# A three-sublayer decoder kernel in raw Bass: time-mix attention, WKV cross-attention and gated FFN, with each batch's FFN interleaved into the next batch's attention

A Trainium2 kernel in raw Bass, reviewed for correctness before it was run.

## The reference

~~~python
import numpy as np
import jax
import jax.numpy as jnp
def _softmax(x, axis=-1):
    return jax.nn.softmax(x, axis=axis)
def _gelu(x):
    return jax.nn.gelu(x, approximate=True)
def _silu(x):
    return jax.nn.silu(x)
def _sigmoid(x):
    return jax.nn.sigmoid(x)
def _layernorm(x, axis=-1, eps=1e-05):
    m = jnp.mean(x, axis=axis, keepdims=True)
    v = jnp.var(x, axis=axis, keepdims=True)
    return (x - m) / jnp.sqrt(v + eps)
def _scatter_add(tgt, idx, src, axis=0):
    return tgt.at[idx].add(src)
def _segment_sum(src, seg, n):
    return jax.ops.segment_sum(src, seg, n)
kernel_name = 'mk_decoder_preln_d1_seqx_r4_e6a87b'
def setup_inputs(seed: int=0):
    np.random.seed(seed)
    _w = jnp.asarray
    def _rec_inputs():
        import jax
        import jax.numpy as jnp
        _rk = jax.random.key(seed)
        x = 0.0001212 + 1 * jax.random.normal(jax.random.fold_in(_rk, 1), (4, 512, 512), jnp.float32)
        _lenS = 512 - jax.random.randint(jax.random.fold_in(_rk, 7), (4,), 0, max(1, 512 // 4) + 1, jnp.int32)
        _lenS2 = 512 - jax.random.randint(jax.random.fold_in(_rk, 8), (4,), 0, max(1, 512 // 4) + 1, jnp.int32)
        _ctx_2048P = jax.random.normal(jax.random.fold_in(_rk, 11), (4, 16, 512), jnp.float32)
        _ctx_2048c = jax.random.dirichlet(jax.random.fold_in(_rk, 511), 0.3 * jnp.ones((16,), jnp.float32), (4, 512))
        _ctx_2048t = jnp.einsum('bsk,bkd->bsd', _ctx_2048c, _ctx_2048P)
        _ctx_2048t = _ctx_2048t * jax.lax.rsqrt(jnp.mean(jnp.square(_ctx_2048t)) + 1e-12) * 0.953939
        ctx_2048 = 0.000173663 + 1.0001 * (_ctx_2048t + 0.3 * jax.random.normal(jax.random.fold_in(_rk, 611), (4, 512, 512), jnp.float32))
        return (x, ctx_2048)
    x, ctx_2048 = _rec_inputs()
    def _L0_attn_setup():
        import jax, jax.numpy as jnp
        import numpy as np
        B, T, D = (4, 1024, 512)
        LAYER_ID, N_LAYERS = (0, 12)
        LN_EPS = 1e-05
        def _wkv(w, u, k, v):
            Bb, Tt, Dd = k.shape
            neg_ew = -jnp.exp(w)
            def step(carry, kv):
                aa, bb, pp = carry
                kt, vt = kv
                qt = jnp.maximum(pp, kt + u)
                e1 = jnp.exp(pp - qt)
                e2 = jnp.exp(kt + u - qt)
                out = (e1 * aa + e2 * vt) / (e1 * bb + e2)
                pp_new = jnp.maximum(pp + neg_ew, kt)
                f1 = jnp.exp(pp - pp_new)
                f2 = jnp.exp(kt - pp_new)
                return ((f1 * aa + f2 * vt, f1 * bb + f2, pp_new), out)
            init = (jnp.zeros((Bb, Dd), k.dtype), jnp.zeros((Bb, Dd), k.dtype), jnp.full((Bb, Dd), -1e+38, k.dtype))
            kT = jnp.swapaxes(k, 0, 1)
            vT = jnp.swapaxes(v, 0, 1)
            _, outT = jax.lax.scan(step, init, (kT, vT))
            return jnp.swapaxes(outT, 0, 1)
        key = jax.random.key(seed)
        ks = jax.random.split(key, 9)
        s = 0.02
        x = jax.random.normal(ks[0], (B, T, D), jnp.float32)
        Wk = jax.random.normal(ks[1], (D, D), jnp.float32) * s
        Wv = jax.random.normal(ks[2], (D, D), jnp.float32) * s
        Wr = jax.random.normal(ks[3], (D, D), jnp.float32) * s
        Wo = jax.random.normal(ks[4], (D, D), jnp.float32) * s
        tm_k = jax.random.uniform(ks[5], (1, 1, D), jnp.float32)
        tm_v = jax.random.uniform(ks[6], (1, 1, D), jnp.float32)
        tm_r = jax.random.uniform(ks[7], (1, 1, D), jnp.float32)
        ratio_0_to_1 = LAYER_ID / max(N_LAYERS - 1, 1)
        ratio_1_to_almost_0 = 1.0 - LAYER_ID / N_LAYERS
        i = jnp.arange(D, dtype=jnp.float32)
        time_decay = -5.0 + 8.0 * (i / (D - 1)) ** (0.7 + 1.3 * ratio_0_to_1)
        zigzag = (jnp.arange(D) % 3 - 1).astype(jnp.float32) * ratio_1_to_almost_0
        time_first = jnp.full((D,), jnp.log(jnp.float32(0.3))) + zigzag
        ln_g = jnp.ones((D,), jnp.float32)
        ln_b = jnp.zeros((D,), jnp.float32)
        return {'x': x, 'Wk': Wk, 'Wv': Wv, 'Wr': Wr, 'Wo': Wo, 'tm_k': tm_k, 'tm_v': tm_v, 'tm_r': tm_r, 'time_decay': time_decay, 'time_first': time_first, 'ln_g': ln_g, 'ln_b': ln_b}
    _L0_attn_all = _L0_attn_setup()
    _L0_attn_in = {k: v for k, v in _L0_attn_all.items() if k in ('Wk', 'Wv', 'Wr', 'Wo', 'tm_k', 'tm_v', 'tm_r', 'time_decay', 'time_first', 'ln_g', 'ln_b')}
    del _L0_attn_all
    def _L0_xattn_setup():
        import jax, jax.numpy as jnp
        import numpy as np
        B_DIM, T_DIM, C_DIM = (16, 256, 512)
        def _wkv(w, u, k, v):
            Bn, Tn, Cn = k.shape
            NEG_INF = jnp.float32(-1e+38)
            def step(carry, kv_t):
                p, q, o = carry
                kt, vt = kv_t
                no = jnp.maximum(o, u + kt)
                A = jnp.exp(o - no)
                E = jnp.exp(u + kt - no)
                y = (A * p + E * vt) / (A * q + E)
                no2 = jnp.maximum(w + o, kt)
                A2 = jnp.exp(w + o - no2)
                E2 = jnp.exp(kt - no2)
                return ((A2 * p + E2 * vt, A2 * q + E2, no2), y)
            init = (jnp.zeros((Bn, Cn), k.dtype), jnp.zeros((Bn, Cn), k.dtype), jnp.full((Bn, Cn), NEG_INF, k.dtype))
            kT = jnp.moveaxis(k, 1, 0)
            vT = jnp.moveaxis(v, 1, 0)
            _, yT = jax.lax.scan(step, init, (kT, vT))
            return jnp.moveaxis(yT, 0, 1)
        key = jax.random.key(seed)
        k1, k2, k3, k4 = jax.random.split(key, 4)
        w = -jnp.exp(jax.random.normal(k1, (C_DIM,), jnp.float32))
        u = jax.random.normal(k2, (C_DIM,), jnp.float32)
        k = jax.random.normal(k3, (B_DIM, T_DIM, C_DIM), jnp.float32)
        v = jax.random.normal(k4, (B_DIM, T_DIM, C_DIM), jnp.float32)
        return {'B': B_DIM, 'T': T_DIM, 'C': C_DIM, 'w': w, 'u': u, 'k': k, 'v': v}
    _L0_xattn_all = _L0_xattn_setup()
    _L0_xattn_in = {k: v for k, v in _L0_xattn_all.items() if k in ('w', 'u')}
    del _L0_xattn_all
    def _L0_ffn_setup():
        import jax, jax.numpy as jnp
        import numpy as np
        HIDDEN = 512
        INTER = 1408
        B, S = (2, 512)
        def _ternary(key, shape):
            return jax.random.randint(key, shape, -1, 2).astype(jnp.float32)
        key = jax.random.key(seed)
        ks = jax.random.split(key, 7)
        x = jax.random.normal(ks[0], (B, S, HIDDEN), dtype=jnp.float32)
        gate_w = _ternary(ks[1], (INTER, HIDDEN))
        up_w = _ternary(ks[2], (INTER, HIDDEN))
        down_w = _ternary(ks[3], (HIDDEN, INTER))
        gate_s = jax.random.uniform(ks[4], (INTER,), minval=0.01, maxval=0.1, dtype=jnp.float32)
        up_s = jax.random.uniform(ks[5], (INTER,), minval=0.01, maxval=0.1, dtype=jnp.float32)
        down_s = jax.random.uniform(ks[6], (HIDDEN,), minval=0.01, maxval=0.1, dtype=jnp.float32)
        return {'x': x, 'gate_w': gate_w, 'up_w': up_w, 'down_w': down_w, 'gate_s': gate_s, 'up_s': up_s, 'down_s': down_s}
    _L0_ffn_all = _L0_ffn_setup()
    _L0_ffn_in = {k: v for k, v in _L0_ffn_all.items() if k in ('gate_w', 'up_w', 'down_w', 'gate_s', 'up_s', 'down_s')}
    del _L0_ffn_all
    return {'x': x, 'ctx_2048': ctx_2048, 'L0_attn_Wk': _L0_attn_in['Wk'], 'L0_attn_Wv': _L0_attn_in['Wv'], 'L0_attn_Wr': _L0_attn_in['Wr'], 'L0_attn_Wo': _L0_attn_in['Wo'], 'L0_attn_tm_k': _L0_attn_in['tm_k'], 'L0_attn_tm_v': _L0_attn_in['tm_v'], 'L0_attn_tm_r': _L0_attn_in['tm_r'], 'L0_attn_time_decay': _L0_attn_in['time_decay'], 'L0_attn_time_first': _L0_attn_in['time_first'], 'L0_attn_ln_g': _L0_attn_in['ln_g'], 'L0_attn_ln_b': _L0_attn_in['ln_b'], 'L0_xattn_w': _L0_xattn_in['w'], 'L0_xattn_u': _L0_xattn_in['u'], 'L0_ffn_gate_w': _L0_ffn_in['gate_w'], 'L0_ffn_up_w': _L0_ffn_in['up_w'], 'L0_ffn_down_w': _L0_ffn_in['down_w'], 'L0_ffn_gate_s': _L0_ffn_in['gate_s'], 'L0_ffn_up_s': _L0_ffn_in['up_s'], 'L0_ffn_down_s': _L0_ffn_in['down_s']}
def reference(x, ctx_2048, L0_attn_Wk, L0_attn_Wv, L0_attn_Wr, L0_attn_Wo, L0_attn_tm_k, L0_attn_tm_v, L0_attn_tm_r, L0_attn_time_decay, L0_attn_time_first, L0_attn_ln_g, L0_attn_ln_b, L0_xattn_w, L0_xattn_u, L0_ffn_gate_w, L0_ffn_up_w, L0_ffn_down_w, L0_ffn_gate_s, L0_ffn_up_s, L0_ffn_down_s):
    import jax
    import jax.numpy as jnp
    def _L0_attn_ref(x, Wk, Wv, Wr, Wo, tm_k, tm_v, tm_r, time_decay, time_first, ln_g, ln_b):
        import jax, jax.numpy as jnp
        import numpy as np
        B, T, D = (4, 1024, 512)
        LAYER_ID, N_LAYERS = (0, 12)
        LN_EPS = 1e-05
        def _wkv(w, u, k, v):
            Bb, Tt, Dd = k.shape
            neg_ew = -jnp.exp(w)
            def step(carry, kv):
                aa, bb, pp = carry
                kt, vt = kv
                qt = jnp.maximum(pp, kt + u)
                e1 = jnp.exp(pp - qt)
                e2 = jnp.exp(kt + u - qt)
                out = (e1 * aa + e2 * vt) / (e1 * bb + e2)
                pp_new = jnp.maximum(pp + neg_ew, kt)
                f1 = jnp.exp(pp - pp_new)
                f2 = jnp.exp(kt - pp_new)
                return ((f1 * aa + f2 * vt, f1 * bb + f2, pp_new), out)
            init = (jnp.zeros((Bb, Dd), k.dtype), jnp.zeros((Bb, Dd), k.dtype), jnp.full((Bb, Dd), -1e+38, k.dtype))
            kT = jnp.swapaxes(k, 0, 1)
            vT = jnp.swapaxes(v, 0, 1)
            _, outT = jax.lax.scan(step, init, (kT, vT))
            return jnp.swapaxes(outT, 0, 1)
        xs = jnp.pad(x, ((0, 0), (1, 0), (0, 0)))[:, :-1, :]
        xk = x * tm_k + xs * (1.0 - tm_k)
        xv = x * tm_v + xs * (1.0 - tm_v)
        xr = x * tm_r + xs * (1.0 - tm_r)
        k = jnp.einsum('btd,ed->bte', xk, Wk)
        v = jnp.einsum('btd,ed->bte', xv, Wv)
        r = jax.nn.sigmoid(jnp.einsum('btd,ed->bte', xr, Wr))
        wkv = _wkv(time_decay, time_first, k, v)
        mu = jnp.mean(wkv, axis=-1, keepdims=True)
        var = jnp.mean(jnp.square(wkv - mu), axis=-1, keepdims=True)
        ln = (wkv - mu) * jax.lax.rsqrt(var + LN_EPS) * ln_g + ln_b
        rwkv = r * ln
        return jnp.einsum('btd,ed->bte', rwkv, Wo)
    def _L0_xattn_ref(B, T, C, w, u, k, v):
        import jax, jax.numpy as jnp
        import numpy as np
        B_DIM, T_DIM, C_DIM = (16, 256, 512)
        def _wkv(w, u, k, v):
            Bn, Tn, Cn = k.shape
            NEG_INF = jnp.float32(-1e+38)
            def step(carry, kv_t):
                p, q, o = carry
                kt, vt = kv_t
                no = jnp.maximum(o, u + kt)
                A = jnp.exp(o - no)
                E = jnp.exp(u + kt - no)
                y = (A * p + E * vt) / (A * q + E)
                no2 = jnp.maximum(w + o, kt)
                A2 = jnp.exp(w + o - no2)
                E2 = jnp.exp(kt - no2)
                return ((A2 * p + E2 * vt, A2 * q + E2, no2), y)
            init = (jnp.zeros((Bn, Cn), k.dtype), jnp.zeros((Bn, Cn), k.dtype), jnp.full((Bn, Cn), NEG_INF, k.dtype))
            kT = jnp.moveaxis(k, 1, 0)
            vT = jnp.moveaxis(v, 1, 0)
            _, yT = jax.lax.scan(step, init, (kT, vT))
            return jnp.moveaxis(yT, 0, 1)
        return _wkv(w, u, k, v)
    def _L0_ffn_ref(x, gate_w, up_w, down_w, gate_s, up_s, down_s):
        import jax, jax.numpy as jnp
        import numpy as np
        HIDDEN = 512
        INTER = 1408
        B, S = (2, 512)
        def _ternary(key, shape):
            return jax.random.randint(key, shape, -1, 2).astype(jnp.float32)
        b, s, h = x.shape
        xf = x.reshape(b * s, h)
        g = jnp.einsum('th,ih->ti', xf, gate_w) * gate_s
        u = jnp.einsum('th,ih->ti', xf, up_w) * up_s
        hdn = jax.nn.silu(g) * u
        out = jnp.einsum('ti,hi->th', hdn, down_w) * down_s
        return out.reshape(b, s, -1)
    x = x + _L0_attn_ref(_layernorm(x, axis=-1), L0_attn_Wk, L0_attn_Wv, L0_attn_Wr, L0_attn_Wo, L0_attn_tm_k, L0_attn_tm_v, L0_attn_tm_r, L0_attn_time_decay, L0_attn_time_first, L0_attn_ln_g, L0_attn_ln_b)
    x = x + _L0_xattn_ref(4, 512, 512, L0_xattn_w, L0_xattn_u, _layernorm(x, axis=-1), ctx_2048)
    x = x + _L0_ffn_ref(_layernorm(x, axis=-1), L0_ffn_gate_w, L0_ffn_up_w, L0_ffn_down_w, L0_ffn_gate_s, L0_ffn_up_s, L0_ffn_down_s)
    return x
_drawn_inputs = setup_inputs
def setup_inputs(seed=0):
    import zlib
    import numpy as np
    out = dict(_drawn_inputs(seed))
    spreads = {'L0_attn_ln_g': (1.0, 0.2), 'L0_attn_ln_b': (0.0, 0.364)}
    factors = {'L0_attn_time_decay': 200.0, 'L0_attn_time_first': 200.0}
    for name, (base, spread) in spreads.items():
        noise = np.random.default_rng([zlib.crc32(name.encode()), seed]).standard_normal(out[name].shape)
        drawn = base * np.exp(spread * noise) if base else spread * noise
        out[name] = jnp.asarray(drawn.astype(out[name].dtype))
    for name, factor in factors.items():
        out[name] = (out[name] * factor).astype(out[name].dtype)
    return out
~~~

## The kernel

A first version; none has passed the check yet.

The kernel keeps all weights in SBUF and runs four batches through LayerNorm, time-mix WKV attention, a second WKV over the context, and a ternary gated FFN. Both recurrences become `tensor_tensor_scan` calls along the free axis, with channels on partitions. Division is exp(-ln(den)) plus one Newton step. All engines follow the same step list, in which the 22 FFN units of batch b-1 are spread through the attention steps of batch b. Four PSUM banks rotate over 40 uses per batch, guarded by hand-counted semaphores.

~~~python
from contextlib import ExitStack
import concourse.bass as bass
from concourse import mybir
F32 = mybir.dt.float32
ALU = mybir.AluOpType
ACT = mybir.ActivationFunctionType
P = 128
EPS = 1e-5
LN2 = 0.6931471805599453
DEN_SHIFT = 31
EXP_SET = "natural_log_exp_and_others"
SILU_SET = "silu_and_others"
TM_K, TM_V, TM_R, DECAY, FIRST, LN_G, LN_B, XW, XU = range(9)
N_VEC = 9
def decoder_layer(nc, x, ctx_t, wk_t, wv_t, wr_t, wo_t, vecs_in, gate_t, up_t, down_t, ffn_scales, down_s, out):
    B, T, D = x.shape
    I = gate_t.shape[1]
    C = D // P
    TB = T // P
    NI = I // P
    HALF = T // 2
    HB = HALF // P
    NU = 2 * NI
    NB = 4
    USE_LN1, USE_R, USE_KV = 0, C, 2 * C
    USE_LN2, USE_BACK = 4 * C, 4 * C + TB
    USE_WO = USE_BACK + C
    USE_LN3 = USE_WO + TB
    USE_Y = USE_LN3 + C
    USE_LN4 = USE_Y + TB
    USES = USE_LN4 + C
    assert C == TB == NB and USES % NB == 0
    ctx = ExitStack()
    with ctx:
        def sb(name, *shape, dt=F32):
            return ctx.enter_context(nc.sbuf_tensor("t_" + name, [P, *shape], dt))
        wk, wv, wr, wo = (sb(n, C, D) for n in ("wk", "wv", "wr", "wo"))
        gate, up = sb("gate", C, I), sb("up", C, I)
        down = sb("down", NI, D)
        vecs = sb("vecs", N_VEC, C)
        fsc = sb("fsc", 2, NI)
        dsb = sb("dsb", D)
        ident = sb("ident", P)
        ramp = sb("ramp", T)
        mhalf = sb("mhalf", TB)
        den_bias = sb("den_bias", 1)
        ew, nw = sb("ew", C), sb("nw", C)
        half_g, half_b = sb("half_g", C), sb("half_b", C)
        neg_wp, bonus = sb("neg_wp", C), sb("bonus", C)
        keep, s_old, c_new = sb("keep", C), sb("s_old", C), sb("c_new", C)
        xres = sb("xres", TB, D)
        xf = sb("xf", TB, D)
        z = sb("z", TB, D)
        zt = sb("zt", C, T + 1)
        mixk = sb("mixk", C, T)
        mixv = sb("mixv", C, T)
        tanh_r = sb("tanh_r", C, T)
        z4 = sb("z4", C, T)
        slot = sb("slot", 2, 4, T)
        pmax = sb("pmax", T + 1)
        gap = sb("gap", T)
        inp = sb("inp", T)
        num_st, den_st = sb("num_st", T + 1), sb("den_st", T + 1)
        silu, h = sb("silu", 2, HALF), sb("h", 2, HALF)
        otile = sb("otile", 2, D)
        stats = sb("stats", TB, 6)
        mv = sb("mv", TB, 2)
        veps, rstd, nmr = sb("veps", TB), sb("rstd", TB), sb("nmr", TB)
        scrap = sb("scrap", 2)
        ctxt = mixv
        wkv = zt
        bank = [ctx.enter_context(nc.psum_tensor(f"bank{j}", [P, T], F32)) for j in range(NB)]
        gu = [ctx.enter_context(nc.psum_tensor(f"gu{j}", [P, 2, HALF], F32)) for j in range(2)]
        dacc = [ctx.enter_context(nc.psum_tensor(f"dacc{j}", [P, D], F32)) for j in range(HB)]
        per = {}
        def sem(name, count):
            s = ctx.enter_context(nc.semaphore(name))
            per[s.name] = count
            return s
        x_in, ctx_in = sem("x_in", 16), sem("ctx_in", 16)
        filled = sem("filled", USES)
        stat_done, aggr_done = sem("stat_done", 4 * TB), sem("aggr_done", 4 * TB)
        veps_done, rstd_done = sem("veps_done", 4), sem("rstd_done", 4)
        nmr_done = sem("nmr_done", 1)
        z_done = sem("z_done", 3 * TB)
        zn_done = sem("zn_done", TB)
        zt_done = sem("zt_done", C)
        diff_done = sem("diff_done", C)
        mix_done = sem("mix_done", 3 * C)
        tanh_done = sem("tanh_done", C)
        pmax_done, gap_done = sem("pmax_done", C), sem("gap_done", C)
        newv_done = sem("newv_done", C)
        arg_done, exp_done = sem("arg_done", 4 * C), sem("exp_done", 4 * C)
        ks_done, xexp_done = sem("ks_done", C), sem("xexp_done", 2 * C)
        one_done = sem("one_done", C)
        inp_done = sem("inp_done", 2 * C)
        scan_done = sem("scan_done", 4 * C)
        part_done = sem("part_done", 3 * C)
        num_done, den_done = sem("num_done", 2 * C), sem("den_done", 2 * C)
        log_done, rec_done = sem("log_done", 2 * C), sem("rec_done", 2 * C)
        refine_done = sem("refine_done", 4 * C)
        wkv_done = sem("wkv_done", 2 * C)
        lnt_done, rw_done = sem("lnt_done", C), sem("rw_done", C)
        x1_done, xf_done = sem("x1_done", TB), sem("xf_done", TB)
        z4_done = sem("z4_done", C)
        gu_filled = [sem(f"gu_filled{j}", NU // 2) for j in range(2)]
        silu_done, h_done, downed = sem("silu_done", NU), sem("h_done", NU), sem("downed", NU)
        oscaled = sem("oscaled", TB)
        o_done = sem("o_done", TB)
        stored = [sem(f"stored{j}", 16 * TB // 2) for j in range(2)]
        vec_in, fsc_in = sem("vec_in", 0), sem("fsc_in", 0)
        w_in = {n: sem(f"{n}_in", 0) for n in ("wr", "wk", "wv", "wo", "gate", "up", "down")}
        ident_done, const_done, pre_act, pre_dve = (
            sem("ident_done", 0), sem("const_done", 0), sem("pre_act", 0), sem("pre_dve", 0))
        def need(eng, s, b, k):
            v = b * per[s.name] + k
            if isinstance(v, int) and v <= 0:
                return
            eng.wait_ge(s, v)
        def need_filled(eng, b, n):
            need(eng, filled, b, n + 1)
        READ = [(zt_done, c) for c in range(C)] + [(tanh_done, c) for c in range(C)]
        for c in range(C):
            READ += [(gap_done, c), (newv_done, c)]
        READ += [(s, c) for s in (zn_done, lnt_done, x1_done, ks_done, xf_done, z4_done) for c in range(C)]
        assert len(READ) == USES
        def need_drained(eng, b, n):
            s, c = READ[n - NB]
            need(eng, s, b if n >= NB else b - 1, c + 1)
        A_STEPS = ["ln1", "mix", "r"]
        A_STEPS += ["front0"]
        for c in range(C):
            A_STEPS += [f"front{c + 1}"] * (c + 1 < C) + [f"back{c}", f"fin{c}"]
        A_STEPS += ["ln2", "wo", "ln3", "xfront0"]
        for c in range(C):
            A_STEPS += [f"xfront{c + 1}"] * (c + 1 < C) + [f"xback{c}", f"xfin{c}"]
        A_STEPS += ["y", "ln4"]
        AHEAD = {"mix": 1, "front1": 1, "fin0": 2, "fin1": 2, "fin2": 2, "fin3": 2, "wo": 1, "ln3": 1,
                 "xfront0": 1, "xfin0": 2, "xfin1": 2, "xfin2": 2, "xfin3": 2, "y": 1}
        assert sum(AHEAD.values()) == NU, sum(AHEAD.values())
        F_STEPS = []
        for u in range(NU):
            F_STEPS += [f"unit{u}"]
            if u % NI == 0 and u:
                F_STEPS += [f"out{u // NI - 1}"]
        F_STEPS += ["last", "out1"]
        def overlapped():
            steps, f = [], 0
            left = list(F_STEPS)
            for s in A_STEPS:
                for _ in range(AHEAD.get(s, 0)):
                    steps.append(left.pop(0))
                    while left and not left[0].startswith("unit"):
                        steps.append(left.pop(0))
                steps.append(s)
            assert not left
            return steps
        ORDER_AF = overlapped()
        def run(eng, step):
            for s in A_STEPS:
                step(s, 0, None)
            with eng.Fori(1, B) as b:
                for s in ORDER_AF:
                    step(s, b, b - 1)
            for s in F_STEPS:
                step(s, None, B - 1)
        block = ctx.enter_context(nc.Block())
        @block.sync
        def _(sp):
            sp.dma_start(vecs[:, :, :], vecs_in.rearrange("p (n c) -> p n c", c=C)).then_inc(vec_in, 16)
            def load_x(b):
                need(sp, xf_done, b, 0)
                src = x[b, :, :] if isinstance(b, int) else x[bass.ds(b, 1), :, :].rearrange("a t d -> (a t) d")
                sp.dma_start(xres[:, :, :], src.rearrange("(n p) d -> p n d", p=P)).then_inc(x_in, 16)
            def load_ctx(b):
                need_filled(sp, b, USE_KV + 2 * C - 1)
                src = ctx_t[b, :, :] if isinstance(b, int) else ctx_t[bass.ds(b, 1), :, :].rearrange("a d t -> (a d) t")
                sp.dma_start(ctxt[:, :, :], src.rearrange("(c p) t -> p c t", p=P)).then_inc(ctx_in, 16)
            load_x(0)
            for name, tile, src in (("wr", wr, wr_t), ("wk", wk, wk_t), ("wv", wv, wv_t), ("wo", wo, wo_t)):
                sp.dma_start(tile[:, :, :], src.rearrange("(c p) e -> p c e", p=P)).then_inc(w_in[name], 16)
            sp.dma_start(fsc[:, :, :], ffn_scales.rearrange("p (n i) -> p n i", i=NI)).then_inc(fsc_in, 16)
            sp.dma_start(dsb[:, :], down_s.to_broadcast([P, D])).then_inc(fsc_in, 16)
            for name, tile, src in (("gate", gate, gate_t), ("up", up, up_t)):
                sp.dma_start(tile[:, :, :], src.rearrange("(c p) i -> p c i", p=P)).then_inc(w_in[name], 16)
            sp.dma_start(down[:, :, :], down_t.rearrange("(i p) e -> p i e", p=P)).then_inc(w_in["down"], 16)
            def step(s, b, f):
                if s == "ln1" and not (isinstance(b, int) and b == 0):
                    load_x(b)
                if s == "back3":
                    load_ctx(b)
                if s.startswith("out"):
                    for j in range(HB):
                        n = int(s[3:]) * HB + j
                        need(sp, o_done, f, n + 1)
                        dst = out[f, :, :] if isinstance(f, int) else out[bass.ds(f, 1), :, :].rearrange("a t d -> (a t) d")
                        sp.dma_start(dst[n * P:(n + 1) * P, :], otile[:, n % 2, :]).then_inc(stored[n % 2], 16)
            run(sp, step)
            for j in range(2):
                sp.wait_ge(stored[j], B * per[stored[j].name])
        @block.gpsimd
        def _(pool):
            pool.memset(ident[:, :], 0.0).then_inc(ident_done, 1)
            pool.wait_ge(ident_done, 1)
            pool.affine_select(out=ident[:, :], in_=ident[:, :], compare_op=ALU.not_equal, fill=1.0,
                               base=0, pattern=[[-1, P]], channel_multiplier=1).then_inc(ident_done, 1)
            pool.memset(mhalf[:, :], -0.5).then_inc(ident_done, 1)
            pool.wait_ge(ident_done, 3)
            def step(s, b, f):
                if s in ("ln1", "ln2", "ln3", "ln4"):
                    k = int(s[2:])
                    need(pool, veps_done, b, k)
                    pool.tensor_tensor(rstd[:, :], veps[:, :], mhalf[:, :], ALU.pow).then_inc(rstd_done, 1)
            run(pool, step)
        @block.tensor
        def _(pe):
            pe.wait_ge(ident_done, 2)
            def turn(b, use, tiles):
                for m in range(NB):
                    need_drained(pe, b, use + m)
                    for k in range(NB):
                        last = pe.transpose(bank[m][:, k * P:(k + 1) * P], tiles(m, k), ident[:, :])
                    last.then_inc(filled, 1)
            def project(b, n, w, c, src):
                need_drained(pe, b, n)
                for k in range(C):
                    last = pe.matmul(bank[n % NB][:, :], w[:, k, c * P:(c + 1) * P], src[:, k, :],
                                     start=(k == 0), stop=(k == C - 1))
                last.then_inc(filled, 1)
            def down_unit(u, f):
                hf, i = divmod(u, NI)
                need(pe, h_done, f, u + 1)
                if i == 0:
                    need(pe, oscaled, f, hf * HB)
                for j in range(HB):
                    last = pe.matmul(dacc[j][:, :], h[:, u % 2, j * P:(j + 1) * P], down[:, i, :],
                                     start=(i == 0), stop=(i == NI - 1))
                last.then_inc(downed, 1)
            def step(s, b, f):
                first = isinstance(b, int) and b == 0
                if s == "ln1":
                    need(pe, z_done, b, TB)
                    turn(b, USE_LN1, lambda m, k: z[:, k, m * P:(m + 1) * P])
                elif s == "r":
                    if first:
                        pe.wait_ge(w_in["wr"], 16)
                    need(pe, mix_done, b, 3 * C)
                    for c in range(C):
                        project(b, USE_R + c, wr, c, z)
                elif s.startswith("front"):
                    c = int(s[5:])
                    if first and c == 0:
                        pe.wait_ge(w_in["wk"], 16)
                    project(b, USE_KV + 2 * c, wk, c, mixk)
                    if first and c == 0:
                        pe.wait_ge(w_in["wv"], 16)
                    project(b, USE_KV + 2 * c + 1, wv, c, mixv)
                elif s == "ln2":
                    need(pe, wkv_done, b, C)
                    turn(b, USE_LN2, lambda m, k: wkv[:, k, 1 + m * P:1 + (m + 1) * P])
                    need(pe, zn_done, b, TB)
                    turn(b, USE_BACK, lambda m, k: z[:, k, m * P:(m + 1) * P])
                elif s == "wo":
                    if first:
                        pe.wait_ge(w_in["wo"], 16)
                    need(pe, rw_done, b, C)
                    for m in range(TB):
                        need_drained(pe, b, USE_WO + m)
                        for k in range(C):
                            last = pe.matmul(bank[m][:, :], mixk[:, k, m * P:(m + 1) * P], wo[:, k, :],
                                             start=(k == 0), stop=(k == C - 1))
                        last.then_inc(filled, 1)
                elif s == "ln3":
                    need(pe, z_done, b, 2 * TB)
                    turn(b, USE_LN3, lambda m, k: z[:, k, m * P:(m + 1) * P])
                elif s == "y":
                    need(pe, wkv_done, b, 2 * C)
                    turn(b, USE_Y, lambda m, k: wkv[:, k, 1 + m * P:1 + (m + 1) * P])
                elif s == "ln4":
                    need(pe, z_done, b, 3 * TB)
                    turn(b, USE_LN4, lambda m, k: z[:, k, m * P:(m + 1) * P])
                elif s.startswith("unit"):
                    u = int(s[4:])
                    hf, i = divmod(u, NI)
                    if u == 0:
                        need(pe, z4_done, f, C)
                        pe.wait_ge(w_in["gate"], 16)
                        pe.wait_ge(w_in["up"], 16)
                        pe.wait_ge(w_in["down"], 16)
                    if u >= 2:
                        need(pe, h_done, f, u - 1)
                    for side, w in enumerate((gate, up)):
                        for k in range(C):
                            last = pe.matmul(gu[u % 2][:, side, :], w[:, k, i * P:(i + 1) * P],
                                             z4[:, k, hf * HALF:(hf + 1) * HALF], start=(k == 0), stop=(k == C - 1))
                    last.then_inc(gu_filled[u % 2], 1)
                    if u:
                        down_unit(u - 1, f)
                elif s == "last":
                    down_unit(NU - 1, f)
            run(pe, step)
        @block.scalar
        def _(act):
            act.preload_act_table_set(EXP_SET)
            act.wait_ge(vec_in, 16)
            act.wait_ge(pre_dve, 1)
            act.activation(ew[:, :], ew[:, :], ACT.Exp).then_inc(pre_act, 1)
            act.activation(keep[:, :], keep[:, :], ACT.Exp).then_inc(pre_act, 1)
            act.activation(s_old[:, :], s_old[:, :], ACT.Exp, scale=-1.0).then_inc(pre_act, 1)
            act.wait_ge(fsc_in, 32)
            def step(s, b, f):
                if s == "ln1":
                    for c in range(C):
                        need_filled(act, b, USE_LN1 + c)
                        act.activation(zt[:, c, 1:], bank[c][:, :], ACT.Copy).then_inc(zt_done, 1)
                elif s == "r":
                    act.preload_act_table_set(SILU_SET)
                    for c in range(C):
                        need_filled(act, b, USE_R + c)
                        act.activation(tanh_r[:, c, :], bank[c][:, :], ACT.Tanh, scale=0.5).then_inc(tanh_done, 1)
                elif s.startswith("front"):
                    c = int(s[5:])
                    act.preload_act_table_set(EXP_SET)
                    for m, sign in enumerate((-1.0, 1.0, 1.0, -1.0)):
                        need(act, arg_done, b, 4 * c + m + 1)
                        act.activation(slot[:, c % 2, m, :], slot[:, c % 2, m, :], ACT.Exp, scale=sign).then_inc(exp_done, 1)
                elif s.startswith("back"):
                    c = int(s[4:])
                    act.preload_act_table_set(EXP_SET)
                    need(act, den_done, b, c + 1)
                    act.activation(slot[:, c % 2, 1, :], slot[:, c % 2, 0, :], ACT.Ln, scale=2.0 ** -DEN_SHIFT).then_inc(log_done, 1)
                    need(act, log_done, b, c + 1)
                    act.activation(slot[:, c % 2, 1, :], slot[:, c % 2, 1, :], ACT.Exp, scale=-1.0,
                                   bias=den_bias[:, :]).then_inc(rec_done, 1)
                elif s == "ln2":
                    need(act, nmr_done, b, 1)
                    for t in range(TB):
                        need_filled(act, b, USE_LN2 + t)
                        act.activation(z[:, t, :], bank[t][:, :], ACT.Identity, scale=rstd[:, t:t + 1],
                                       bias=nmr[:, t:t + 1]).then_inc(zn_done, 1)
                    for c in range(C):
                        need_filled(act, b, USE_BACK + c)
                        act.activation(mixk[:, c, :], bank[c][:, :], ACT.Identity, scale=half_g[:, c:c + 1],
                                       bias=half_b[:, c:c + 1]).then_inc(lnt_done, 1)
                elif s.startswith("xfront"):
                    c = int(s[6:])
                    act.preload_act_table_set(EXP_SET)
                    need(act, ks_done, b, c + 1)
                    act.activation(slot[:, c % 2, 1, 1:], slot[:, c % 2, 0, 1:], ACT.Exp, bias=c_new[:, c:c + 1]).then_inc(xexp_done, 1)
                    act.activation(slot[:, c % 2, 3, :], slot[:, c % 2, 0, :], ACT.Exp).then_inc(xexp_done, 1)
                elif s.startswith("xback"):
                    c = int(s[5:])
                    act.preload_act_table_set(EXP_SET)
                    need(act, den_done, b, C + c + 1)
                    act.activation(slot[:, c % 2, 1, :], slot[:, c % 2, 3, :], ACT.Ln).then_inc(log_done, 1)
                    need(act, log_done, b, C + c + 1)
                    act.activation(slot[:, c % 2, 1, :], slot[:, c % 2, 1, :], ACT.Exp, scale=-1.0).then_inc(rec_done, 1)
                elif s == "ln4":
                    for c in range(C):
                        need_filled(act, b, USE_LN4 + c)
                        act.activation(z4[:, c, :], bank[c][:, :], ACT.Copy).then_inc(z4_done, 1)
                elif s.startswith("unit"):
                    u = int(s[4:])
                    act.preload_act_table_set(SILU_SET)
                    need(act, gu_filled[u % 2], f, u // 2 + 1)
                    act.activation(silu[:, u % 2, :], gu[u % 2][:, 0, :], ACT.Silu,
                                   scale=fsc[:, 0, u % NI:u % NI + 1]).then_inc(silu_done, 1)
            run(act, step)
        @block.vector
        def _(dve):
            dve.memset(zt[:, :, 0:1], 0.0)
            dve.memset(pmax[:, 0:1], -1e38)
            dve.memset(num_st[:, 0:1], 0.0)
            dve.memset(den_st[:, 0:1], 0.0)
            dve.memset(scrap[:, :], 0.0)
            dve.memset(gap[:, :], 1.0)
            dve.memset(den_bias[:, :], -DEN_SHIFT * LN2).then_inc(const_done, 1)
            dve.wait_ge(const_done, 1)
            dve.tensor_tensor_scan(ramp[:, :], gap[:, :], gap[:, :], -1.0, ALU.add, ALU.mult).then_inc(const_done, 1)
            dve.wait_ge(vec_in, 16)
            dve.tensor_scalar(neg_wp[:, :], vecs[:, XW, :], 0.0, -1.0, ALU.max, ALU.mult).then_inc(const_done, 1)
            dve.tensor_scalar(keep[:, :], vecs[:, XW, :], 0.0, None, ALU.min).then_inc(const_done, 1)
            dve.wait_ge(const_done, 4)
            dve.tensor_tensor(bonus[:, :], vecs[:, XU, :], neg_wp[:, :], ALU.subtract).then_inc(const_done, 1)
            dve.wait_ge(const_done, 5)
            dve.tensor_scalar(ew[:, :], vecs[:, DECAY, :], 88.0, None, ALU.min)
            dve.tensor_scalar(c_new[:, :], bonus[:, :], 0.0, None, ALU.min)
            dve.tensor_scalar(half_g[:, :], vecs[:, LN_G, :], 0.5, None, ALU.mult)
            dve.tensor_scalar(half_b[:, :], vecs[:, LN_B, :], 0.5, None, ALU.mult)
            dve.tensor_scalar(s_old[:, :], bonus[:, :], 0.0, None, ALU.max).then_inc(pre_dve, 1)
            dve.wait_ge(pre_act, 3)
            dve.tensor_scalar(nw[:, :], ew[:, :], -1.0, None, ALU.mult).then_inc(const_done, 1)
            dve.wait_ge(const_done, 6)
            dve.wait_ge(fsc_in, 32)
            def normalise_stats(b, k, tile, ready):
                for t in range(TB):
                    ready(t)
                    dve.bn_stats(stats[:, t, :], tile(t)).then_inc(stat_done, 1)
                need(dve, stat_done, b, (k + 1) * TB)
                dve.memset(scrap[:, 0:1], 0.0)
                for t in range(TB):
                    dve.bn_aggr(mv[:, t, :], stats[:, t, :]).then_inc(aggr_done, 1)
                need(dve, aggr_done, b, (k + 1) * TB)
                dve.tensor_scalar(veps[:, :], mv[:, :, 1], EPS, None, ALU.add).then_inc(veps_done, 1)
                need(dve, rstd_done, b, k + 1)
            def normalise(b, k, src):
                for t in range(TB):
                    dve.tensor_scalar(z[:, t, :], src[:, t, :], mv[:, t, 0:1], rstd[:, t:t + 1],
                                      ALU.subtract, ALU.mult).then_inc(z_done, 1)
            def refine(b, c, r, num, den):
                sl = slot[:, c % 2]
                need(dve, rec_done, b, r + 1)
                dve.tensor_tensor(sl[:, den, :], sl[:, den, :], sl[:, 1, :], ALU.mult).then_inc(refine_done, 1)
                dve.tensor_tensor(sl[:, num, :], sl[:, num, :], sl[:, 1, :], ALU.mult).then_inc(refine_done, 1)
                need(dve, refine_done, b, 2 * r + 2)
                dve.scalar_tensor_tensor(out=wkv[:, c, 1:], in0=sl[:, den, :], scalar=2.0, in1=sl[:, num, :],
                                         op0=ALU.subtract, op1=ALU.mult, reverse0=True).then_inc(wkv_done, 1)
            def step(s, b, f):
                if s == "ln1":
                    need(dve, x_in, b, 16)
                    normalise_stats(b, 0, lambda t: xres[:, t, :], lambda t: None)
                    need_filled(dve, b - 1, USE_LN4 + C - 1)
                    normalise(b, 0, xres)
                elif s == "mix":
                    need(dve, zt_done, b, C)
                    for c in range(C):
                        step_up = slot[:, c % 2, 0, :]
                        if c >= 2:
                            need(dve, mix_done, b, 3 * (c - 1))
                        dve.tensor_tensor(step_up, zt[:, c, 1:], zt[:, c, 0:T], ALU.subtract).then_inc(diff_done, 1)
                        need(dve, diff_done, b, c + 1)
                        for tm, dst in ((TM_R, z), (TM_K, mixk), (TM_V, mixv)):
                            dve.scalar_tensor_tensor(out=dst[:, c, :], in0=step_up, scalar=vecs[:, tm, c:c + 1],
                                                     in1=zt[:, c, 0:T], op0=ALU.mult, op1=ALU.add).then_inc(mix_done, 1)
                elif s.startswith("front"):
                    c = int(s[5:])
                    sl = slot[:, c % 2]
                    kb, k = bank[(USE_KV + 2 * c) % NB], USE_KV + 2 * c
                    need_filled(dve, b, k)
                    dve.tensor_tensor_scan(pmax[:, 1:], nw[:, c:c + 1].to_broadcast([P, T]), kb[:, :], -1e38,
                                           ALU.add, ALU.max).then_inc(pmax_done, 1)
                    need(dve, pmax_done, b, c + 1)
                    dve.tensor_tensor(gap[:, :], pmax[:, 0:T], kb[:, :], ALU.subtract).then_inc(gap_done, 1)
                    need(dve, gap_done, b, c + 1)
                    first = vecs[:, FIRST, c:c + 1]
                    dve.tensor_scalar(sl[:, 0, :], gap[:, :], nw[:, c:c + 1], 0.0, ALU.add, ALU.max).then_inc(arg_done, 1)
                    dve.tensor_scalar(sl[:, 1, :], gap[:, :], ew[:, c:c + 1], None, ALU.min).then_inc(arg_done, 1)
                    dve.tensor_scalar(sl[:, 2, :], gap[:, :], first, 0.0, ALU.subtract, ALU.min).then_inc(arg_done, 1)
                    dve.tensor_scalar(sl[:, 3, :], gap[:, :], first, 0.0, ALU.subtract, ALU.max).then_inc(arg_done, 1)
                elif s.startswith("back"):
                    c = int(s[4:])
                    sl = slot[:, c % 2]
                    n = USE_KV + 2 * c + 1
                    vb = bank[n % NB]
                    need_filled(dve, b, n)
                    need(dve, exp_done, b, 4 * c + 1)
                    dve.tensor_tensor(inp[:, :], sl[:, 0, :], vb[:, :], ALU.mult).then_inc(inp_done, 1)
                    need(dve, exp_done, b, 4 * c + 2)
                    dve.tensor_tensor_scan(den_st[:, 1:], sl[:, 1, :], sl[:, 0, :], 0.0, ALU.mult, ALU.add).then_inc(scan_done, 1)
                    need(dve, inp_done, b, c + 1)
                    dve.tensor_tensor_scan(num_st[:, 1:], sl[:, 1, :], inp[:, :], 0.0, ALU.mult, ALU.add).then_inc(scan_done, 1)
                    need(dve, exp_done, b, 4 * c + 4)
                    dve.tensor_tensor(gap[:, :], sl[:, 3, :], vb[:, :], ALU.mult).then_inc(newv_done, 1)
                    need(dve, scan_done, b, 2 * c + 2)
                    dve.tensor_tensor(sl[:, 0, :], sl[:, 2, :], den_st[:, 0:T], ALU.mult).then_inc(part_done, 1)
                    dve.tensor_tensor(sl[:, 2, :], sl[:, 2, :], num_st[:, 0:T], ALU.mult).then_inc(part_done, 1)
                    need(dve, part_done, b, 2 * c + 1)
                    dve.tensor_tensor(sl[:, 0, :], sl[:, 0, :], sl[:, 3, :], ALU.add).then_inc(den_done, 1)
                    need(dve, part_done, b, 2 * c + 2)
                    need(dve, newv_done, b, c + 1)
                    dve.tensor_tensor(sl[:, 2, :], sl[:, 2, :], gap[:, :], ALU.add).then_inc(num_done, 1)
                elif s.startswith("fin"):
                    c = int(s[3:])
                    need(dve, num_done, b, c + 1)
                    refine(b, c, c, 2, 0)
                elif s == "ln2":
                    normalise_stats(b, 1, lambda t: bank[t][:, :], lambda t: need_filled(dve, b, USE_LN2 + t))
                    dve.scalar_tensor_tensor(out=nmr[:, :], in0=mv[:, :, 0], scalar=-1.0, in1=rstd[:, :],
                                             op0=ALU.mult, op1=ALU.mult).then_inc(nmr_done, 1)
                    for c in range(C):
                        need(dve, lnt_done, b, c + 1)
                        dve.scalar_tensor_tensor(out=mixk[:, c, :], in0=tanh_r[:, c, :], scalar=1.0, in1=mixk[:, c, :],
                                                 op0=ALU.add, op1=ALU.mult).then_inc(rw_done, 1)
                elif s == "wo":
                    for t in range(TB):
                        need_filled(dve, b, USE_WO + t)
                        dve.tensor_tensor(xres[:, t, :], bank[t][:, :], xres[:, t, :], ALU.add).then_inc(x1_done, 1)
                elif s == "ln3":
                    normalise_stats(b, 2, lambda t: xres[:, t, :], lambda t: need(dve, x1_done, b, t + 1))
                    normalise(b, 2, xres)
                elif s.startswith("xfront"):
                    c = int(s[6:])
                    n = USE_LN3 + c
                    need_filled(dve, b, n)
                    dve.memset(slot[:, c % 2, 1, 0:1], 1.0).then_inc(one_done, 1)
                    dve.scalar_tensor_tensor(out=slot[:, c % 2, 0, :], in0=ramp[:, :], scalar=neg_wp[:, c:c + 1],
                                             in1=bank[n % NB][:, :], op0=ALU.mult, op1=ALU.add).then_inc(ks_done, 1)
                elif s.startswith("xback"):
                    c = int(s[5:])
                    sl = slot[:, c % 2]
                    if c == 0:
                        need(dve, ctx_in, b, 16)
                    v = ctxt[:, c, :]
                    decay = keep[:, c:c + 1].to_broadcast([P, T])
                    need(dve, xexp_done, b, 2 * c + 2)
                    dve.tensor_tensor(inp[:, :], sl[:, 3, :], v, ALU.mult).then_inc(inp_done, 1)
                    dve.tensor_tensor_scan(den_st[:, 1:], decay, sl[:, 3, :], 0.0, ALU.mult, ALU.add).then_inc(scan_done, 1)
                    need(dve, inp_done, b, C + c + 1)
                    dve.tensor_tensor_scan(num_st[:, 1:], decay, inp[:, :], 0.0, ALU.mult, ALU.add).then_inc(scan_done, 1)
                    need(dve, one_done, b, c + 1)
                    dve.tensor_tensor(sl[:, 2, :], sl[:, 1, :], v, ALU.mult).then_inc(part_done, 1)
                    need(dve, scan_done, b, 2 * C + 2 * c + 2)
                    dve.scalar_tensor_tensor(out=sl[:, 3, :], in0=den_st[:, 0:T], scalar=s_old[:, c:c + 1],
                                             in1=sl[:, 1, :], op0=ALU.mult, op1=ALU.add).then_inc(den_done, 1)
                    need(dve, part_done, b, 2 * C + c + 1)
                    dve.scalar_tensor_tensor(out=sl[:, 2, :], in0=num_st[:, 0:T], scalar=s_old[:, c:c + 1],
                                             in1=sl[:, 2, :], op0=ALU.mult, op1=ALU.add).then_inc(num_done, 1)
                elif s.startswith("xfin"):
                    c = int(s[4:])
                    need(dve, num_done, b, C + c + 1)
                    refine(b, c, C + c, 2, 3)
                elif s == "y":
                    if f is not None:
                        need(dve, o_done, f, TB)
                    for t in range(TB):
                        need_filled(dve, b, USE_Y + t)
                        dve.tensor_tensor(xf[:, t, :], bank[t][:, :], xres[:, t, :], ALU.add).then_inc(xf_done, 1)
                elif s == "ln4":
                    normalise_stats(b, 3, lambda t: xf[:, t, :], lambda t: need(dve, xf_done, b, t + 1))
                    normalise(b, 3, xf)
                elif s.startswith("unit"):
                    u = int(s[4:])
                    need(dve, silu_done, f, u + 1)
                    if u >= 2:
                        need(dve, downed, f, u - 1)
                    dve.scalar_tensor_tensor(out=h[:, u % 2, :], in0=gu[u % 2][:, 1, :],
                                             scalar=fsc[:, 1, u % NI:u % NI + 1], in1=silu[:, u % 2, :],
                                             op0=ALU.mult, op1=ALU.mult).then_inc(h_done, 1)
                elif s.startswith("out"):
                    hf = int(s[3:])
                    need(dve, downed, f, (hf + 1) * NI)
                    for j in range(HB):
                        n = hf * HB + j
                        need(dve, stored[n % 2], f, 16 * (n // 2))
                        dve.tensor_tensor(otile[:, n % 2, :], dacc[j][:, :], dsb[:, :], ALU.mult).then_inc(oscaled, 1)
                        need(dve, oscaled, f, n + 1)
                        dve.tensor_tensor(otile[:, n % 2, :], otile[:, n % 2, :], xf[:, n, :], ALU.add).then_inc(o_done, 1)
            run(dve, step)
def kernel(**inputs):
    import numpy as _np
    import concourse.bacc as _bacc
    from concourse import mybir as _mybir
    from concourse.bass_utils import run_bass_kernel_spmd as _run
    def columns(v):
        return _np.asarray(v).reshape(-1, P).T
    def turned(w):
        return _np.ascontiguousarray(_np.asarray(w).T)
    arrays = {
        "x": _np.ascontiguousarray(inputs["x"]),
        "ctx_t": _np.ascontiguousarray(_np.asarray(inputs["ctx_2048"]).transpose(0, 2, 1)),
        "wk_t": turned(inputs["L0_attn_Wk"]),
        "wv_t": turned(inputs["L0_attn_Wv"]),
        "wr_t": turned(inputs["L0_attn_Wr"]),
        "wo_t": turned(inputs["L0_attn_Wo"]),
        "vecs": _np.ascontiguousarray(_np.concatenate([columns(inputs[n]) for n in (
            "L0_attn_tm_k", "L0_attn_tm_v", "L0_attn_tm_r", "L0_attn_time_decay", "L0_attn_time_first",
            "L0_attn_ln_g", "L0_attn_ln_b", "L0_xattn_w", "L0_xattn_u")], axis=1)),
        "gate_t": turned(inputs["L0_ffn_gate_w"]),
        "up_t": turned(inputs["L0_ffn_up_w"]),
        "down_t": turned(inputs["L0_ffn_down_w"]),
        "ffn_scales": _np.ascontiguousarray(_np.concatenate(
            [columns(inputs["L0_ffn_gate_s"]), columns(inputs["L0_ffn_up_s"])], axis=1)),
        "down_s": _np.ascontiguousarray(_np.asarray(inputs["L0_ffn_down_s"]).reshape(1, -1)),
    }
    nc = _bacc.Bacc("TRN2", target_bir_lowering=False, num_devices=1)
    args = [nc.dram_tensor("in_" + n, a.shape, _mybir.dt.from_np(a.dtype), kind="ExternalInput").ap() for n, a in arrays.items()]
    out = nc.dram_tensor("out", arrays["x"].shape, _mybir.dt.float32, kind="ExternalOutput").ap()
    decoder_layer(nc, *args, out)
    r = _run(nc, [{"in_" + n: a for n, a in arrays.items()}], core_ids=[0])
    return r.results[0]["out"]
~~~

## The check

The check is the build for the chip, then a run in the instruction-level simulator with its race detector on. The run must end, and the outputs must be finite and agree with the reference within bounds. The ways it can end:

A. it passes
B. a data race: two accesses to the same memory (SBUF, PSUM or DRAM) that nothing orders, a PSUM bank conflict among them
C. a semaphore race: a wait that different increments can meet, or an increment or clear that is not ordered with a wait and can change what the wait sees
D. deadlock or hang: instructions wait on each other for ever, whether the build finds the cycle, the simulator stops, or the run times out
E. NaN or inf turns up in an output or on the way
F. wrong values: finite, but they differ from the reference by more than the check allows
G. a read of memory that was never written or still holds another tile's data, or an access out of bounds
H. the build refuses the kernel: no space, an operand or instruction that the hardware rules do not allow, or a check of the builder such as low-precision accumulation
I. the chip stops the program with an error

## The review, before the run

**Space.** The SBUF tensors sum to about 206,300 bytes per partition. The Trainium skill's SBUF page gives about 208 KiB (212,992 bytes) usable on trn2, so they fit. PSUM holds four `bank`, two `gu` and two `dacc` tensors of 2 KiB each, exactly eight banks. About 60 semaphores are used.

**Bank rotation.** Uses are LN1 0-3, R 4-7, KV 8-15, LN2 16-19, BACK 20-23, WO 24-27, LN3 28-31, Y 32-35, LN4 36-39. `READ` lists the last reader of each in that order, and `need_drained` takes entry n-4. For n<4 it wraps to `z4_done` of batch b-1. LN2 banks have two readers, but ACT waits on `nmr_done`, which follows every `bn_stats`. In `gu`, DVE waits for `silu_done` before reading the second half, so ACT and DVE never share the bank.

**Counts per trip.** These match their `per` values:
- `z_done` 12, `mix_done` 12, `exp_done` 16, `scan_done` 8+8, `part_done` 8+4.
- `refine_done` 16, `wkv_done` 8, `h_done` 22, `gu_filled` 11 each, `stored` 32 each.
- `AHEAD` sums to 22, and `out0` follows `unit11`, which holds `down_unit(10)`.

**Deadlock.** Every engine walks the same order, and each wait names an earlier step or an acyclic chain inside the same step. `down_unit(11)` runs in `unit12` and needs two `oscaled` from `out0`, which comes earlier. SP's `load_ctx` at `back3` needs only `filled` through use 15.

**Reused buffers.**
- `z` has five writers per batch; each follows a `filled` or ACT wait that proves the PE reads are over.
- `wkv = zt`: column 0 is zeroed once and never rewritten. PE's Y transposes precede the next LN1.
- `ctxt = mixv`: the DMA waits for the last V projection. The next `mix` follows the DVE reads in `xback`.
- `xres` reload waits on `xf_done`. `xf` is rewritten only after `need(dve, o_done, f, TB)`.
- `z4` is rewritten after `filled` of LN4, and PE issues that after `unit21`.
- `slot` alternates on c%2. `front2` comes after `fin0`, and `rec_done` closes ACT's accesses.
- `otile` waits for the store two tiles earlier, so stores on one semaphore do not overlap.

**Same-engine dependencies.** Every DVE read of a fresh DVE result has a wait, for example `diff_done`, `pmax_done`, `gap_done`, `inp_done`, `scan_done`, `part_done`, `refine_done`, `oscaled`. ACT's Ln-to-Exp pair has `log_done`. The Trainium skill's VectorE page calls for exactly this.

The place that deserves least trust is in `back`. `sl[:, 0, :] = sl[:, 2, :] * den_st` is followed with no wait by the in-place `sl[:, 2, :] * num_st`. That is a write after a read on one in-order engine. It is the barest pair in the file.

**Numerics.**
- The reference uses f1 = exp(pp - pp_new), which equals exp(min(ew, gap)); f2, e1 and e2 match with signs (-1, 1, 1, -1).
- `time_decay` reaches 600. The clamp at 88 gives ew about 1.65e38, and -1e38 - 1.65e38 stays finite.
- At t=0 the exponentials are 1, 0, 0, 1, so the output is v.
- The time-mix denominator stays at or above about 1 and within tens of thousands, so Ln is safe. The 2^-31 scale is undone by `den_bias`.
- Cross-attention w is negative, so `neg_wp` is zero, and `keep`, `s_old` and `c_new` reproduce the ratio. `slot[...,1,0:1]` is set to 1.
- sigmoid = 0.5(1+tanh(r/2)) matches `half_g` and `half_b`.

**Layouts.** Transposed weights, `columns()`, the half/tile index n = 2*hf+j and the `vecs` order agree with the reference. A `start` on the second half of `gu` clears written-bits but not the first half's data, as the skill's PSUM page states; that first group is already complete.

**Uninitialised reads.** `pmax`, `num_st`, `den_st` and `zt` column 0 are set before `const_done`; all `[1:]` ranges are written first.

**Remaining doubt.** Many register-valued waits inside `Fori`, GpSimd `ALU.pow` and `reverse0=True` rest on the builder accepting them.

Chances: A 0.63, B 0.10, C 0.03, D 0.04, E 0.03, F 0.05, G 0.02, H 0.09, I 0.01.

Forecast: A.

## The result

The version passed the check.

## Why

The one run shown is the pass, so what follows is read from the code. No slip named here was run.

**The rotating banks.** Forty uses per batch share four PSUM banks, and 40 is a multiple of 4. Use n waits for the reader of use n-4 through `s, c = READ[n - NB]`. For n below 4 the negative index picks `z4_done`, and `b if n >= NB else b - 1` shifts the batch. In batch 0 the value is at most 0 and `need` returns.

The LN2 banks have two readers. ACT starts only after `need(act, nmr_done, b, 1)`, which follows every `bn_stats`, so `zn_done` covers both. Had `READ` named DVE's statistics there, that entry alone would let PE overwrite a bank that ACT still reads; here the separate `need(pe, zn_done, b, TB)` before the BACK transposes would still hold PE back.

**The interleaved FFN.** All engines walk `ORDER_AF`, and `AHEAD` sums to 22. `out0` sits after `unit11`, where PE has run `down_unit(10)` and `downed` has reached 11. In `unit12`, PE reaches `down_unit(11)` and waits for two `oscaled`, which DVE raises in the earlier `out0`.

Placing `out0` after `unit13` would close a cycle. PE would wait in `unit12`, before issuing `unit13`. DVE would wait in `unit13` for a `silu_done` that needs PE's `unit13`, before reaching `out0`.

**FFN buffers across batches.** Units 0 and 1 have no wait on `gu`, but PE passed `last`, which needs all 22 `h_done` of the previous batch. `dacc` is restarted only after `need(pe, oscaled, f, hf * HB)`.

**Shared storage.** `ctxt = mixv` is not overwritten early because `load_ctx` waits for use `USE_KV + 2 * C - 1`, the last V projection. One use less would let the DMA overwrite what PE reads. `wkv = zt` is safe across batches because PE's Y transposes precede the LN1 transposes that ACT waits for.

**DVE after DVE.** In the steps, DVE's fresh results are read after a wait on their semaphore, for example `need(dve, part_done, b, 2 * c + 1)`. The unguarded pair in `back` is a read of `sl[:, 2, :]` followed by an in-place write of it on the same engine. The race detector accepted it.

**`ident_done`.** PE waits for 2 while GpSimd raises it three times. The first raise is waited for before `affine_select` is issued. The `mhalf` memset comes later on the same engine, so 2 means that the identity is complete only if instructions complete in order there. The detector raised no objection.

**Numbers.**
- The reference's exponents reduce to `gap`: pp - pp_new equals min(ew, gap), and the other three are clamped at zero; the four slots are exponentiated with signs (-1, 1, 1, -1).
- `time_decay` reaches 600. The clamp at 88 gives about 1.65e38, and -1e38 - 1.65e38 is still an fp32 number. A clamp at 88.7 gives about 3.3e38, and the sum would overflow to -inf on the way.
- In time-mix, `den_st` times exp(pp) is a running sum of exp(k), and pp never falls below the k just taken in, so `den_st` is bounded by 512 times the exponential of the spread of k.
- In cross-attention both parts are scaled by exp(-max(u, 0)), so the ratio is unchanged.

**What is not settled.** One pass does not show how close the result lies to the bounds, whether the Newton step in `refine` is needed, or how much slack the SBUF has. The tensors listed sum to about 205,900 bytes per partition before any padding.

## On a chip

A simulator pass does not show that each hand-named set in `preload_act_table_set` holds what is called under it; a function missing from the active set gives wrong values with no error, which a load placed before every activation that needs one normally prevents. This rests on the skill page on ScalarE and on the code; no run on a chip is shown.

## The review in hindsight

The forecast was right. The deciding steps were the trace of `need_drained` around the batch wrap, and the observation that every engine walks one step list with each wait naming an earlier step or an acyclic chain inside the same step. With the per-batch counts and the list of reused buffers these answer most of the race and deadlock cases.

The doubt about the pair in `back` was left as a doubt, and the detector raised no objection. The build doubts (`ALU.pow`, `reverse0=True`, register-valued waits in `Fori`) were left as doubts, and nothing printed could have closed them before the run.

There is one real gap. The review did not examine `pe.wait_ge(ident_done, 2)` against three increments. There, as at other waits for part of a count such as `need(dve, part_done, b, 2 * c + 1)`, the count alone does not say which instructions have finished, and case C depends on it. In-order completion on GpSimd would close it, but the review does not say so.

## What to carry to other kernels

When several engines interleave two pieces of work, check that all of them walk one list, then place each wait's increment at an earlier step or in a chain without a cycle inside the same step, the wrap between trips included. When a pool of PSUM banks rotates, write down the last reader of each use, and where a bank has two readers make the second wait for the first. When a wait asks for fewer counts than a semaphore will receive, name the increments that can meet it.
